# A change to a kernel

A Trainium2 kernel in raw Bass. Each change is traced through the code before it is run; then its result is given, and at the end why.

## The inputs

The reference program's inputs, by name, type and shape:

~~~text
L0_attn_x: float32 [4, 512, 128]
L0_attn_qkv_w: float32 [384, 128]
L0_attn_qkv_b: float32 [384]
L0_attn_proj_w: float32 [128, 128]
L0_attn_proj_b: float32 [128]
L0_attn_rel_emb: float32 [16, 199, 8]
L0_ffn_gate_w: float32 [8, 128]
L0_ffn_w1: float32 [8, 128, 352]
L0_ffn_w2: float32 [8, 352, 128]
L0_ffn_w3: float32 [8, 128, 352]
L0_ffn_sw1: float32 [128, 192]
L0_ffn_sw2: float32 [192, 128]
L0_ffn_sw3: float32 [128, 192]
~~~

## The kernel

This version passes the check below. Parts that the changes do not touch are left out, as marked.

~~~python
from contextlib import ExitStack
import concourse.bass as bass
from concourse import mybir
ALU = mybir.AluOpType
ACT = mybir.ActivationFunctionType
AX = mybir.AxisListType.X
F32 = mybir.dt.float32
F32R = mybir.dt.float32r
BF16 = mybir.dt.bfloat16
P = 128
B, N, D = 4, 512, 128
NT = N // P
E, EH, SH = 8, 352, 192
EPS = 1e-5
H, HD = 16, 8
NJ = H // 4
REACH = 99
NREL = 2 * REACH + 1
RW = NREL + 1
WIN = P + 2 * (REACH + 1)
OFF = P - (REACH + 1)
NEG = -1e8
QW = 232
QL = 32
QP = QL + NREL + QL + 1
ROW = H * QP
QS = P * (ROW + 1)
SCALE = float(1.0 / (8.0 ** 0.5))
def chunks(width):
    return [(c, min(P, width - c)) for c in range(0, width, P)]
EC, SC = chunks(EH), chunks(SH)
XC = [SC] + [EC] * E
UNITS = [(x, c) for x in range(E + 1) for c in range(len(XC[x]))]
NU = len(UNITS)
WUP = SH + E * EH
WUP_AT = [0] + [SH + e * EH for e in range(E)]
WUP_PARTS = [(0, SH)] + [(SH + i * 2 * EH, SH + (i + 1) * 2 * EH) for i in range(E // 2)]
SMALL_AT = [0, E, E + 6, E + 6 + NJ, E + 6 + 2 * NJ, E + 6 + 2 * NJ + E * E]
WIDE_AT = [0, NJ * P, 2 * NJ * P] + [2 * NJ * P + i * D for i in range(1, 5)]
H_BANKS = [(0, 2), (1, 3), (6, 7)]
GATE_STAGES = 7
NSLOT = 5
QT_CHUNKS = [[t for t in (qt - 1, qt, qt + 1) if 0 <= t < NT] for qt in range(NT)]
FIRST, MERGED, LAST, HEADS, BOTH, TAIL = range(6)
TURNS = (1, B - 1, 1, 1, B - 1, 1)
PIECES = 8 * NJ
NR = 2 * NJ
SIDE = [("gate", 0), ("flip", 0), ("v", 0)] + [("proj", i) for i in range(NJ)]
for i in range(NJ):
    SIDE += [("piece", 4 * i + g) for g in range(4)] + [("proj", NJ + i)]
SIDE += [("piece", m) for m in range(4 * NJ, PIECES)]
def merged_order():
    order, k = [], 1
    for u, (xi, c) in enumerate(UNITS):
        order.append(("unit", u))
        if u == 0:
            order.append(("side", 0))
        if u >= 2:
            order.append(("side", k))
            k += 1
        order.append(("hidden", u))
        order += [("split", SIDE[i][1]) for i in (k - 2, k - 1) if u >= 2 and i >= 0 and SIDE[i][0] == "proj"]
        if xi and c:
            order += [("down", (xi - 1, c - 1)), ("side", k)]
            k += 1
    order += [("side", i) for i in range(k, len(SIDE))]
    order += [("down", (E, 0)), ("down", (E, 1))]
    done = [step for n, step in enumerate(order) if step[0] != "split" or step not in order[:n]]
    assert sum(kind == "split" for kind, _ in done) == 2 * NJ
    return done
ORDER = merged_order()
AHEAD = (17, 20)
def on_scalar(section, m):
    return m % 4 != 0 if section == MERGED else m % 2 == 1
def moved(section, m):
    act = sum(on_scalar(section, k) for k in range(m + 1))
    return (m + 1 - act, act)
def rl_slot(n):
    return (n - (NR - NSLOT)) % NSLOT
def side_bank(section, k):
    return 7 - k % 2 if section == MERGED else k % 8
def h_banks(section, u):
    if section == BOTH:
        return (2 * u % 3, (2 * u + 1) % 3)
    return H_BANKS[u % 2] if section == MERGED else H_BANKS[u % 3]
def head_steps(norm_at):
    turns = []
    for n in range(NT * H + 13):
        steps = []
        if n < NT * H:
            steps += [("dot", n), ("score", n)]
        if 0 <= n - 1 < NT * H:
            steps.append(("low", n - 1))
        if 0 <= n - 3 < NT * H:
            steps += [("turn", n - 3), ("exp", n - 3)]
        m = n - 5
        if 0 <= m < NT * H:
            steps.append(("pv", m))
            if m % H == H - 1:
                steps.append(("keep", m // H))
        if m >= H:
            qt = m // H - 1
            if m % H == 0:
                steps.append(("back", qt))
            if m % H == norm_at:
                steps.append(("norm", qt))
            steps += {4: [("oT", qt)], 6: [("proj", qt), ("add", qt)], 7: [("stat", qt)]}.get(m % H, [])
        turns.append([s for s in steps if 0 <= s[1]])
    return turns
STEPS = {HEADS: head_steps(2), BOTH: head_steps(0)}
TURNED = [s for turn in STEPS[HEADS] for s in turn if s[0] in ("turn", "back", "oT", "proj")]
SPARE = 6
def both_order():
    turn = iter(range(len(STEPS[BOTH])))
    order, beside = [], []
    slots = 2 + 2 * NU + NT * (E + 1) - SPARE
    def heads(times=1):
        for _ in range(times):
            i = sum(kind == "heads" for kind, _ in order)
            used = (i + 1) * len(STEPS[BOTH]) // slots > i * len(STEPS[BOTH]) // slots and i < slots
            n = next(turn) if used else None
            order.append(("heads", n))
            order.extend(beside)
            beside.clear()
            order.append(("after", n))
            if n == len(STEPS[BOTH]) - 1:
                order.append(("variances", 0))
                beside.append(("standardize", 0))
    order.append(("flip", 0))
    beside.append(("low_part", 0))
    heads(2)
    for u, (xi, c) in enumerate(UNITS):
        for half in range(2):
            order.append(("up", (u, half)))
            if half:
                beside.append(("hidden", u))
            elif 1 <= u <= GATE_STAGES:
                beside.append(("gating", u - 1))
            heads()
        if xi and c:
            for t in (2 * c - 2, 2 * c - 1):
                order.append(("down", (xi - 1, t)))
                if t == NT - 1:
                    beside.append(("gather", xi - 1))
                heads()
    for t in range(NT):
        order.append(("down", (E, t)))
        if t == NT - 1:
            beside.append(("gather", E))
        heads()
    assert next(turn, None) is None
    return order
BOTH_ORDER = both_order()
def slot(section, kind, n):
    return 6 if section == BOTH else 4 + TURNED.index((kind, n)) % 3
def dot_bank(section, n):
    return 4 + n % 2 if section == BOTH else n % 4
def y_bank(section, xi):
    return 3 if section == BOTH else 4 + xi % 2
def gate_bank(section):
    return 3 if section == BOTH else 7
def flip_bank(section):
    return 2 if section == BOTH else 6
class Count:
    def __init__(self, sem, *pers):
        self.sem, self.pers = sem, pers
    def start(self, b):
        k, turn = b
        return turn * self.pers[k] if k in (MERGED, BOTH) else 0, sum(t * p for t, p in zip(TURNS[:k], self.pers[:k]))
    def before(self, b):
        at, base = self.start(b)
        return at + base
    def at(self, b, n):
        at, base = self.start(b)
        return at + (base + n)
def macaron_kernel(nc, x_d, w1_d, w2_d, w3_d, sw1_d, sw2_d, sw3_d, small_d, wide_d, rel_d, ident_d, out_d,
                   scratch, qk_d, v_d):
    with ExitStack() as ctx:
        def sb(name, shape, dt=F32):
            return ctx.enter_context(nc.sbuf_tensor(name, shape, dt))
        def count(name, *pers):
            return Count(ctx.enter_context(nc.semaphore(name)), *pers)
        def sem(name):
            return ctx.enter_context(nc.semaphore(name))
        bank = ctx.enter_context(nc.psum_tensor("bank", [P, 8, 512], F32))
        w1_hi = sb("w1_hi", [P, WUP], F32R); w1_lo = sb("w1_lo", [P, WUP], F32R)
        w3_hi = sb("w3_hi", [P, WUP], F32R); w3_lo = sb("w3_lo", [P, WUP], F32R)
        w2 = sb("w2", [P, E, len(EC), D]); sw2 = sb("sw2", [P, len(SC), D])
        small = sb("small", [P, E + 6 + 2 * NJ + E * E])
        gate, part, bq, bk, tri = (small[:, c0:c1] for c0, c1 in zip(SMALL_AT, SMALL_AT[1:]))
        tri = tri.rearrange("p (a b) -> p a b", a=E)
        wide = sb("wide", [P, WIDE_AT[-1]])
        wq, wk, wv, wp, bv, bp = (wide[:, c0:c1] for c0, c1 in zip(WIDE_AT, WIDE_AT[1:]))
        wq = wq.rearrange("p (j c) -> p j c", j=NJ); wk = wk.rearrange("p (j c) -> p j c", j=NJ)
        bks = sb("bks", [P, NJ]); bq_lo = sb("bq_lo", [P, NJ]); bk_lo = sb("bk_lo", [P, NJ])
        rel = sb("rel", [P, NJ, RW]); rel_hi = sb("rel_hi", [P, NJ, RW], F32R); relr = sb("relr", [P, NJ, RW], F32R)
        ident = sb("ident", [P, P]);
        mhalf = sb("mhalf", [P, NT])
        x = sb("x", [P, (B + 1) * NT, D])
        stats = sb("stats", [P, NT, 6]); mv = sb("mv", [P, NT, 2]); ve = sb("ve", [P, NT]); rstd = sb("rstd", [P, NT])
        xn = sb("xn", [P, 2, NT, D]); xnT = sb("xnT", [P, N]); xnT2 = sb("xnT2", [P, N]); xhi = sb("xhi", [P, N], F32R); xlo = sb("xlo", [P, N], F32R)
        gmax = sb("gmax", [P, NT]); gl = sb("gl", [P, NT, E]); gp = sb("gp", [P, NT, E]); gsum = sb("gsum", [P, NT])
        ginv = sb("ginv", [P, NT]); above = sb("above", [P, NT, E, E]); level = sb("level", [P, NT, E, E])
        rank = sb("rank", [P, NT, E]); comb = sb("comb", [P, NT, E])
        th = sb("th", [P, 2, N]); hs = sb("hs", [P, 2, N]); gT = sb("gT", [P, 2, len(EC), N]); acc = sb("acc", [P, NT, D])
        hi = sb("hi", [P, 2, N], F32R); lo = sb("lo", [P, 2, N])
        qk = sb("qk", [P, 2 * NJ, N], F32R); v = sb("v", [P, NT, H, HD + 1])
        band = sb("band", [P, max(NSLOT * 4 * 2 * QP, 2 * H * WIN)])
        rl = band[:, 0:NSLOT * 4 * 2 * QP].rearrange("p (n g t r) -> p n g t r", n=NSLOT, g=4, t=2)
        w1 = band[:, 0:WUP]; w3 = band[:, WUP:2 * WUP]
        skew = band[:, 0:2 * H * WIN].rearrange("p (a h w) -> p a h w", a=2, h=H)
        sc = sb("sc", [P, 4, 3 * P]); smax = sb("smax", [P, 4])
        pT = sb("pT", [P, 3, 3 * P])
        oT = sb("oT", [P, N]); orec = sb("orec", [P, H]); on = sb("on", [P, 2, H, HD]); onT = sb("onT", [P, 2, P]); xb = sb("xb", [P, NT, D])
        s_g0 = sem("s_g0"); s_wsh = sem("s_wsh"); s_w = sem("s_w"); s_rp = sem("s_rp"); s_x0 = sem("s_x0"); s_edge = sem("s_edge"); s_wup = sem("s_wup"); s_wdown = sem("s_wdown"); s_whi = sem("s_whi"); s_wlo = sem("s_wlo"); s_x = sem("s_x"); s_cst = sem("s_cst"); s_fill = sem("s_fill"); s_rel = sem("s_rel")
        paced = sem("paced")
        def in_ffn(name, n):
            return count(name, n, n, 0, 0, n, n)
        def in_side(name, n):
            return count(name, 0, n, n, 0, 0, 0)
        def in_heads(name, n):
            return count(name, 0, 0, 0, n, n, 0)
        s_stats = count("s_stats", 2 * NT, 2 * NT, NT, NT, NT, 0); s_mv = count("s_mv", 2 * NT, 2 * NT, NT, NT, NT, 0)
        s_ve = count("s_ve", 2, 2, 1, 1, 1, 0); s_rstd = count("s_rstd", 2, 2, 1, 1, 1, 0)
        s_xn = count("s_xn", 2 * NT, 2 * NT, NT, NT, NT, 0)
        s_tr, s_xnT, s_xhi, s_xlo = (in_ffn(name, 1) for name in ("s_tr", "s_xnT", "s_xhi", "s_xlo"))
        s_tr2 = in_side("s_tr2", 1); s_xnT2 = in_side("s_xnT2", 1)
        s_gate = in_ffn("s_gate", 1); s_gl = in_ffn("s_gl", 2); s_gp = in_ffn("s_gp", 1); s_gv = in_ffn("s_gv", 8)
        s_comb = in_ffn("s_comb", 1)
        s_h, s_th, s_hs, s_g = (in_ffn(name, NU) for name in ("s_h", "s_th", "s_hs", "s_g"))
        s_y = in_ffn("s_y", E + 1); s_acc = in_ffn("s_acc", E + 1)
        s_v = in_side("s_v", 1); s_vb = in_side("s_vb", 1)
        s_p, s_hi, s_lo, s_qk = (in_side(name, 2 * NJ) for name in ("s_p", "s_hi", "s_lo", "s_qk"))
        s_r = in_side("s_r", PIECES)
        s_rl = [count(f"s_rl{i}", 0, moved(MERGED, PIECES - 1)[i], moved(LAST, PIECES - 1)[i], 0, 0, 0) for i in range(2)]
        s_rw = [in_side(f"s_rw{i}", 32 * len(range(i, NR, NSLOT))) for i in range(NSLOT)]
        s_qkvw = sem("s_qkvw"); s_flushed = sem("s_flushed"); s_band = sem("s_band")
        s_tile = [in_heads(f"s_tile{i}", 32) for i in range(NT)]
        s_sk = [in_heads(f"s_sk{i}", 64 * NT // 2) for i in range(2)]
        s_s, s_sc, s_t, s_pT, s_pv = (in_heads(name, NT * H) for name in ("s_s", "s_sc", "s_t", "s_pT", "s_pv"))
        s_low = [in_heads(f"s_low{i}", NT * H // 2) for i in range(2)]
        s_orec, s_on, s_xb, s_ot, s_onT, s_y2, s_x2, s_keep, s_back = (
            in_heads(name, NT) for name in ("s_orec", "s_on", "s_xb", "s_ot", "s_onT", "s_y2", "s_x2", "s_keep", "s_back"))
        s_out = sem("s_out")
        block = ctx.enter_context(nc.Block())
        def hold(eng):
            eng.sem_inc(paced, 1)
        def ffn_row(b):
            return {FIRST: (0, 1, 0), MERGED: (b[1], 1, 1), BOTH: (b[1], -1, B - 1), TAIL: (0, 1, 0)}[b[0]]
        def head_row(b):
            return (b[1], -1, B - 2) if b[0] == BOTH else (0, 1, B - 1)
        def side_row(b):
            return (b[1], 1, 0) if b[0] == MERGED else (0, 1, B - 1)
        def row_ahead(b):
            return (b[1], 1, 2) if b[0] == MERGED else (0, 1, 1)
        def xt(row, t):
            turn, factor, first = row
            return x[:, bass.ds(turn * (factor * NT) + (first * NT + t), 1), :].rearrange("p a d -> p (a d)")
        def left_bank(eng, b, k):
            kind, i = SIDE[k]
            if kind == "piece":
                who = on_scalar(b[0], i)
                eng.wait_ge(s_rl[who].sem, s_rl[who].at(b, moved(b[0], i)[who]))
            elif kind == "proj":
                eng.wait_ge(s_lo.sem, s_lo.at(b, i + 1))
            else:
                read = {"gate": s_gl, "flip": s_xnT2, "v": s_vb}[kind]
                eng.wait_ge(read.sem, read.at(b, 2 if kind == "gate" else 1))
        def scores_window(qt):
            return (REACH + 1 if qt == 0 else 0), (WIN - (REACH + 1) if qt == NT - 1 else WIN)
        def piece(b, k):
            n, g = divmod(SIDE[k][1], 4)
            return (rl[:, rl_slot(n), g, :, QL:QL + NREL],
                    bank[:, side_bank(b[0], k), 0:2 * RW].rearrange("p (t r) -> p t r", t=2)[:, :, 0:NREL])
        def slot_written(eng, b, k):
            n = SIDE[k][1] // 4
            if n >= NSLOT:
                eng.wait_ge(s_rw[n % NSLOT].sem, s_rw[n % NSLOT].at(b, 32))
                hold(eng)
        def scores_of(n):
            lo_c, hi_c = scores_window(n // H)
            return sc[:, n % 4, OFF + lo_c:OFF + hi_c]
        def out_of_reach(i, a):
            rows = slice(32 * a, 32 * a + 32)
            return [skew[rows, i, :, c0:c1] for c0, c1 in ((0, 32 * a), (32 * a + QW, WIN)) if c0 < c1]
        def left_band(eng, i):
            for n in (range(NR - NSLOT, NR - 2), range(NR - 2, NR))[i]:
                eng.wait_ge(s_rw[n % NSLOT].sem, s_rw[n % NSLOT].at((HEADS, 0), 0))
        def fill_band(eng, fill, groups):
            for i in range(2):
                left_band(eng, i)
                for a in groups:
                    for edge in out_of_reach(i, a):
                        fill(edge, NEG).then_inc(s_band, 1)
        @block.sync
        def _(sp):
            def load_x(k, loaded):
                sp.dma_start(x[:, k * NT:(k + 1) * NT, :], x_d[k].rearrange("(t p) d -> p t d", p=P)).then_inc(loaded, 16)
            load_x(0, s_x0)
            sp.dma_start(ident[:], ident_d).then_inc(s_g0, 16)
            sp.dma_start(w1[:, 0:SH], sw1_d).then_inc(s_wsh, 16)
            sp.dma_start(w3[:, 0:SH], sw3_d).then_inc(s_wsh, 16)
            for dst, src in ((w1, w1_d), (w3, w3_d)):
                sp.dma_start(dst[:, SH:].rearrange("p (e h) -> p e h", e=E), src.rearrange("e d h -> d e h")).then_inc(s_wup, 16)
            for c, (r, m) in enumerate(SC):
                sp.dma_start(sw2[0:m, c, :], sw2_d[r:r + m, :]).then_inc(s_wdown, 16)
            for c, (r, m) in enumerate(EC):
                sp.dma_start(w2[0:m, :, c, :], w2_d[:, r:r + m, :].rearrange("e p d -> p e d")).then_inc(s_wdown, 16)
            sp.dma_start(wide[:], wide_d).then_inc(s_w, 16)
            for k in range(1, B):
                load_x(k, s_x)
            sp.sem_inc(s_flushed, 1)
# ... lines 313 to 344 left out
            def load_skew(row, qt):
                turn, factor, first = row
                for a in range(4):
                    src = bass.AP(scratch.tensor, scratch.offset + turn * (factor * NT * QS) + ((first * NT + qt) * QS + 32 * a * (ROW + 1) + QL - 1),
                                  [[ROW, 32], [QP, H], [1, QW]])
                    sp.dma_start(skew[32 * a:32 * a + 32, qt % 2, :, 32 * a:32 * a + QW], src).then_inc(s_sk[qt % 2].sem, 16)
            def load_tile(row, t):
                turn, factor, first = row
                at = bass.ds(turn * factor + first, 1)
                sp.dma_start(qk[:, :, t * P:(t + 1) * P].bitcast(F32),
                             qk_d[at].rearrange("a p (j n) -> (a p) j n", n=N)[:, :, t * P:(t + 1) * P]).then_inc(s_tile[t].sem, 16)
                sp.dma_start(v[:, t].rearrange("p h d -> p (h d)"),
                             v_d[at].rearrange("a p (t f) -> (a p) t f", t=NT)[:, t, :]).then_inc(s_tile[t].sem, 16)
# ... lines 358 to 374 left out
            def put(b):
                sp.wait_ge(s_acc.sem, s_acc.at(b, E + 1))
                hold(sp)
                turn, factor, first = ffn_row(b)
                sp.dma_start(out_d[bass.ds(turn * factor + first, 1)].rearrange("a (t p) d -> p (a t) d", p=P),
                             x[:, bass.ds(turn * (factor * NT) + first * NT, NT), :]).then_inc(s_out, 16)
# ... lines 381 to 397 left out
            def rsqrt(b, l):
                pool.wait_ge(s_ve.sem, s_ve.at(b, l + 1))
                nc.gpsimd.tensor_tensor(rstd[:], ve[:], mhalf[:], ALU.pow).then_inc(s_rstd.sem, 1)
            def low_weights(parts):
                for k in parts:
                    c0, c1 = WUP_PARTS[k]
                    for i, (whole, first, second) in enumerate(((w1, w1_hi, w1_lo), (w3, w3_hi, w3_lo))):
                        pool.wait_ge(s_whi, 2 * k + i + 1)
                        nc.gpsimd.tensor_tensor(second[:, c0:c1], whole[:, c0:c1], first[:, c0:c1].bitcast(F32),
                                                ALU.subtract).then_inc(s_wlo, 1)
# ... lines 408 to 420 left out
            def heads(b):
                for n in range(1, NT * H, 2):
                    pool.wait_ge(s_sc.sem, s_sc.at(b, n + 1))
                    scored = scores_of(n)
                    nc.gpsimd.tensor_tensor(scored, scored, smax[:, n % 4:n % 4 + 1].broadcast_to(scored.shape),
                                            ALU.subtract).then_inc(s_low[1].sem, 1)
# ... lines 427 to 433 left out
            def tile_statistics(b, l, row, t):
                nc.vector.bn_stats(stats[:, t, :], xt(row, t)).then_inc(s_stats.sem, 1)
                dve.wait_ge(s_stats.sem, s_stats.at(b, l * NT + t + 1))
                hold(dve)
                nc.vector.bn_aggr(mv[:, t, :], stats[:, t, :]).then_inc(s_mv.sem, 1)
            def variances(b, l):
                dve.wait_ge(s_mv.sem, s_mv.at(b, l * NT + NT))
                nc.vector.tensor_scalar(ve[:], mv[:, :, 1], EPS, None, ALU.add).then_inc(s_ve.sem, 1)
            def statistics(b, l, row):
                for t in range(NT):
                    nc.vector.bn_stats(stats[:, t, :], xt(row, t)).then_inc(s_stats.sem, 1)
                dve.wait_ge(s_stats.sem, s_stats.at(b, l * NT + NT))
                hold(dve)
                for t in range(NT):
                    nc.vector.bn_aggr(mv[:, t, :], stats[:, t, :]).then_inc(s_mv.sem, 1)
                variances(b, l)
            def standardize(b, l, row, to):
                dve.wait_ge(s_rstd.sem, s_rstd.at(b, l + 1))
                hold(dve)
                for t in range(NT):
                    nc.vector.tensor_scalar(xn[:, to, t, :], xt(row, t), mv[:, t, 0:1],
                                            rstd[:, t:t + 1], ALU.subtract, ALU.mult).then_inc(s_xn.sem, 1)
            def gating(b, stage):
                def done(n):
                    dve.wait_ge(s_gv.sem, s_gv.at(b, n))
# ... lines 459 to 490 left out
            def low_part(b):
                dve.wait_ge(s_xhi.sem, s_xhi.at(b, 1))
                hold(dve)
                dve.wait_ge(s_xnT.sem, s_xnT.at(b, 1))
                nc.vector.tensor_tensor(xlo[:], xnT[:], xhi[:].bitcast(F32), ALU.subtract).then_inc(s_xlo.sem, 1)
            def hidden(b, u):
                xi, c = UNITS[u]
                m = XC[xi][c][1]
                n = u
                dve.wait_ge(s_th.sem, s_th.at(b, n + 1))
                h1, h3 = h_banks(b[0], u)
                nc.vector.scalar_tensor_tensor(hs[0:m, u % 2, :], th[0:m, u % 2, :], 1.0, bank[0:m, h1, :],
                                               ALU.add, ALU.mult).then_inc(s_hs.sem, 1)
                dve.wait_ge(s_hs.sem, s_hs.at(b, n + 1))
                nc.vector.tensor_tensor(gT[0:m, xi % 2, c, :], hs[0:m, u % 2, :], bank[0:m, h3, :],
                                        ALU.mult).then_inc(s_g.sem, 1)
# ... lines 507 to 537 left out
            def ffn(b):
                low_part(b)
                for u in range(NU):
                    unit(b, u)
                gather(b, E - 1)
                gather(b, E)
# ... lines 544 to 575 left out
            def split(b, i):
                dve.wait_ge(s_hi.sem, s_hi.at(b, i + 1))
                hold(dve)
                dve.wait_ge(s_lo.sem, s_lo.at(b, i + 1))
                keep = part[:, 0:1] if i < NJ else part[:, 3:4]
                nc.vector.scalar_tensor_tensor(qk[:, i, :], hi[:, i % 2, :].bitcast(F32), keep, lo[:, i % 2, :], ALU.mult, ALU.add).then_inc(s_qk.sem, 1)
# ... lines 582 to 595 left out
            def lower(b, n):
                dve.wait_ge(s_sc.sem, s_sc.at(b, n + 1))
                scored = scores_of(n)
                nc.vector.tensor_scalar(scored, scored, smax[:, n % 4:n % 4 + 1], None, ALU.subtract).then_inc(s_low[n % 2].sem, 1)
            def normalize(b, qt):
                o = bank[:, slot(b[0], "back", qt), :].rearrange("p (h d) -> p h d", h=H)
                dve.wait_ge(s_back.sem, s_back.at(b, qt + 1))
                nc.vector.reciprocal(orec[:], o[:, :, HD]).then_inc(s_orec.sem, 1)
                dve.wait_ge(s_orec.sem, s_orec.at(b, qt + 1))
                nc.vector.tensor_tensor(on[:, qt % 2], o[:, :, 0:HD], orec[:].unsqueeze(2).broadcast_to([P, H, HD]),
                                        ALU.mult).then_inc(s_on.sem, 1)
            def project(b, qt):
                dve.wait_ge(s_xb.sem, s_xb.at(b, NT))
                hold(dve)
                dve.wait_ge(s_y2.sem, s_y2.at(b, qt + 1))
                hold(dve)
                nc.vector.tensor_tensor(xt(head_row(b), qt), bank[:, slot(b[0], "proj", qt), 0:D],
                                        xb[:, qt, :], ALU.add).then_inc(s_x2.sem, 1)
# ... lines 614 to 696 left out
            def flip(b):
                act.wait_ge(s_tr.sem, s_tr.at(b, 1))
                nc.scalar.copy(xhi[:], bank[:, flip_bank(b[0]), :]).then_inc(s_xhi.sem, 1)
                nc.scalar.copy(xnT[:], bank[:, flip_bank(b[0]), :]).then_inc(s_xnT.sem, 1)
            def unit(b, u):
                xi, c = UNITS[u]
                m = XC[xi][c][1]
                act.wait_ge(s_h.sem, s_h.at(b, u + 1))
                if u >= 2:
                    act.wait_ge(s_hs.sem, s_hs.at(b, u - 1))
                nc.scalar.activation(th[0:m, u % 2, :], bank[0:m, h_banks(b[0], u)[0], :], ACT.Tanh, scale=0.5).then_inc(s_th.sem, 1)
                if u == 1:
                    act.wait_ge(s_gl.sem, s_gl.at(b, 2))
                    nc.scalar.activation(gp[:], gl[:], ACT.Exp).then_inc(s_gp.sem, 1)
            def ffn(b):
                flip(b)
                for u in range(NU):
                    unit(b, u)
# ... lines 715 to 782 left out
            def flip(b):
                for t in range(NT):
                    if b[0] == FIRST:
                        pe.wait_ge(s_xn.sem, s_xn.at(b, t + 1))
                    elif t == 0:
                        pe.wait_ge(s_xn.sem, s_xn.before(b))
                    ins = nc.tensor.transpose(bank[:, flip_bank(b[0]), t * P:(t + 1) * P], xn[:, 0, t, :], ident[:])
                ins.then_inc(s_tr.sem, 1)
# ... lines 791 to 836 left out
            def gates(b, at):
                pe.wait_ge(s_xnT.sem, s_xnT.at(b, 1))
                if b[0] == BOTH:
                    pe.wait_ge(s_acc.sem, s_acc.before(b))
                for t in range(NT):
                    ins = mm(bank[:, at, t * E:(t + 1) * E], xnT[:, t * P:(t + 1) * P], gate[:], start=True, stop=True)
                ins.then_inc(s_gate.sem, 1)
            def ffn(b):
                flip(b)
                pe.wait_ge(s_xhi.sem, s_xhi.at(b, 1))
                hold(pe)
                for u, (xi, c) in enumerate(UNITS):
                    up(b, u)
                    if u == 0:
                        gates(b, gate_bank(b[0]))
                    if xi and c:
                        down(b, xi - 1, range(2 * c - 2, 2 * c))
                down(b, E, range(NT))
# ... lines 855 to 887 left out
            def drain(b):
                for k in range(len(SIDE) - (2 if b[0] == MERGED else 8), len(SIDE)):
                    left_bank(pe, b, k)
                    hold(pe)
# ... lines 892 to 909 left out
            def free_slot(b, kind, n):
                ring = 1 if b[0] == BOTH else 3
                i = TURNED.index((kind, n))
                if i >= ring:
                    was, m = TURNED[i - ring]
                    read = {"turn": s_pT, "back": s_on, "oT": s_onT, "proj": s_x2}[was]
                    pe.wait_ge(read.sem, read.at(b, m + 1))
# ... lines 917 to 993 left out
_OUTS = [((B, N, D), "float32")]
def kernel(**inputs):
# ... lines 996 to 1000 left out
    def copies(w):
        w = w.reshape(NJ, 4, 1, HD, -1)
        return _np.broadcast_to(w, (NJ, 4, 4, HD, w.shape[-1])).reshape(NJ, P, -1)
# ... lines 1004 to 1012 left out
    arrays = {
# ... lines 1014 to 1016 left out
        "bq": copies(bqkv[0])[:, :, 0].T, "bk": copies(bqkv[1])[:, :, 0].T, "bv": _np.tile(bqkv[2], (P, 1)),
        "wp": a["attn_proj_w"].T, "bp": _np.tile(a["attn_proj_b"], (P, 1)),
# ... lines 1019 to 1026 left out
    args = [nc.dram_tensor(f"in_{k}", v.shape, _mybir.dt.from_np(v.dtype), kind="ExternalInput").ap() for k, v in by_name.items()]
    for i, (shape, dtype) in enumerate(_OUTS):
        args.append(nc.dram_tensor(f"out_{i}", shape, _mybir.dt.from_np(_np.dtype(dtype)), kind="ExternalOutput").ap())
    scratch = nc.dram_tensor("scratch", (B * NT * QS,), _mybir.dt.float32, kind="Internal").ap()
    qk = nc.dram_tensor("qk_rows", (B, P, 2 * NJ * N), _mybir.dt.float32, kind="Internal").ap()
    v = nc.dram_tensor("v_rows", (B, P, NT * H * (HD + 1)), _mybir.dt.float32, kind="Internal").ap()
# ... lines 1033 to 1036 left out
~~~

## The check

Each version is built for the chip and then run in the instruction-level simulator with its race detector on. The run must end, and the outputs must be finite and agree with the reference within bounds. A version can fail by a data race, a semaphore race, a deadlock, NaN or inf, wrong values, a read of memory that it has not written, or a refusal by the build. The simulator fills memory that was never written with NaN and refuses most reads of bytes that still belong to an earlier tile.

## Change 1, to the kernel above

~~~diff
--- before.py
+++ after.py
@@ -109,7 +109,7 @@
     return turns
 STEPS = {HEADS: head_steps(2), BOTH: head_steps(0)}
 TURNED = [s for turn in STEPS[HEADS] for s in turn if s[0] in ("turn", "back", "oT", "proj")]
-SPARE = 6
+SPARE = 0
 def both_order():
     turn = iter(range(len(STEPS[BOTH])))
     order, beside = [], []
~~~

### Trace

1. The diff has one hunk: `SPARE = 6` becomes `SPARE = 0`. It enters only `slots = 2 + 2 * NU + NT * (E + 1) - SPARE` inside `both_order()`. No buffer, shape, bank or semaphore declaration changes. What changes is where the `heads` turns, and what follows the last of them, fall in `BOTH_ORDER`.

2. Constants. `SC = chunks(192)` has 2 chunks and `EC = chunks(352)` has 3. `NU = 2 + 8*3 = 26`. Before, `slots = 2 + 52 + 4*9 - 6 = 84`; after, 90. `len(STEPS[BOTH]) = NT * H + 13 = 77`.

3. How many heads slots are really appended? `heads(2)` gives 2. The units give two each, 52. The `down` loop runs for xi = 1..8 and c = 1, 2 with two tiles each: 8*4 = 32. The final loop over t gives 4. The total is 90, numbered i = 0..89. So 90 slots use every call, and 84 left the last six without a turn.

4. Are all 77 turns still emitted? The test is `(i + 1) * 77 // slots > i * 77 // slots`.
   - i = 0: 77//90 = 0, so no turn and n is None.
   - i = 1: 154//90 = 1 against 0, so turn 0.
   - i = 45: 3542//90 = 39 against 3465//90 = 38, so turn 38.
   - i = 89: 6930//90 = 77 against 6853//90 = 76, so turn 76.

   All 77 are consumed, and `assert next(turn, None) is None` holds. The build does not stop there.

5. What happens around the last turn? For n == 76 the body runs `order.append(("heads", n))`, `order.extend(beside)`, `beside.clear()`, `order.append(("after", n))`, then `order.append(("variances", 0))` and `beside.append(("standardize", 0))`. An item put in `beside` reaches `order` only through `order.extend(beside)` in a later heads call.
   Before the change, turn 76 came at i = 83: 84*77//84 = 77 against 83*77//84 = 76. Call i = 84 then flushed `standardize`.
   After it, turn 76 comes at i = 89, the last call. Nothing follows but the assert and `return order`. The assert checks `turn`, not `beside`. `("standardize", 0)` is therefore absent from `BOTH_ORDER`.

6. Is another side item lost the same way? `("gather", E)` is appended at t = 3 before that iteration's `heads()`, so it is flushed at i = 89. `low_part` is flushed at i = 0. Each `hidden` and `gating` has a following call. Only `standardize` is lost.

7. Who depends on it? `standardize` issues four `tensor_scalar` instructions with `.then_inc(s_xn.sem, 1)`. `s_xn` is declared with `2 * NT, 2 * NT, NT, NT, NT, 0`, so each BOTH turn is meant to add 4. PE's `flip` outside FIRST does `pe.wait_ge(s_xn.sem, s_xn.before(b))` at t == 0.
   The value due before BOTH turn 0 is 8 + 7*8 + 4 + 4 = 72, all from the earlier sections, so that wait passes. Before BOTH turn 1, `start` gives 1*4 + 72 = 76. The semaphore remains at 72.

8. Could other increments supply the four? The printed `s_xn` increment is only the one in `standardize`. The loop that walks `BOTH_ORDER` on each engine is not printed, but the order carries exactly this item so that it is called from there. The last item still in the list is `variances`, which increments `s_ve`; Pool's `rsqrt` can then raise `s_rstd`, but neither touches `s_xn`.

9. Can a race be met before that wait? In BOTH turn 0 the same steps run in the same relative order, spaced more widely. `variances` waits on `s_mv` at NT, and the statistics of tile 3 are in turn 76 (m = 71, m % 16 = 7, qt = 3), ahead of it. `project` waits on `s_xb` and `s_y2`. The shared bank 6 is released by `free_slot` with ring 1, which counts reads and not slots. `ve` would be rewritten only late in turn 1, behind attention work that PE, stuck in `flip`, cannot issue. Bodies of `down` and `heads` are partly unprinted; no printed line opens a race here.

10. Forecast: the dropped `("standardize", 0)` is certain on every schedule. `s_xn` stops at 72, PE waits for 76 at the second BOTH turn, and the engines fed by its transposes wait behind it. A hang is expected, ahead of any wrong output.

Verdict before the run: it deadlocks (chance of passing: 3 in 100).

### Result

The version deadlocked.

~~~text
DeadlockException: Deadlock detected!
simulate(): machine quiescent with 16 timeline(s) still parked — deadlock:
  The program has branches, so an instruction said to be still to come may never run.
  Core 0: PE is stuck at I-6472 (Matmult, kernel.py:789): s_xn (Sem119) is 40 and must be >= 44. Everything found on this core that adds to it has run; DVE I-2201 (TensorScalarPtr, kernel.py:454) is the last in program order.
  Core 0: PL is stuck at I-712 (TensorTensor, kernel.py:425): s_sc (Sem161) is 128 and must be >= 130. DVE I-8327 (ISA, kernel.py:593) adds 1 on each pass of its loop, and DVE is stuck in that loop at I-2210; 63 more instructions would add to it.
  Core 0: DV
~~~

## Trying a fix

Steps 5 and 7 found it: `("standardize", 0)` stays in `beside`. With `B - 1` = 3 MERGED turns, step 7's 72 and 76 should be 8 + 24 + 4 + 4 = 40 and 44, PE's numbers for `s_xn`. The cut message's Pool wait follows. A last flush must supply it.

~~~diff
--- before.py
+++ after.py
@@ -149,4 +149,5 @@
             beside.append(("gather", E))
         heads()
+    order.extend(beside)
     assert next(turn, None) is None
     return order
~~~

`standardize` now follows `variances` at the end of each BOTH turn, adding its four to `s_xn` before PE's next `flip`. It also follows `gather` for E and the last `project`, so the wait at `flip` orders more, not less. All 90 slots remain in use. The main risk is a left-out walker that handles this item only between `heads` and `after`, or a fault in later turns that the hang hid. Both look unlikely. Chance of passing: 88 in 100.

The patched version passed the check.

The run confirms that the flush cures the fault, though no chip ran it. `SPARE = 0` stays; the overlap of `standardize` with the last `down` steps is given up. "A last flush must supply it" is too strong: a `heads()` call left after turn 76 would flush it too. The forecast's words on the walker and on the last `project` guessed at left-out lines; the pass shows only that the walker handles the item there.

## Why change 1 failed

The rule comes from the code: an item put in `beside` reaches `order` only if a `heads()` call comes after it. Before the change calls 84 to 89, which took no turn, protected `standardize`. A chip would hang too: the Trainium skill's page "Debugging Trainium Hangs" names an unsatisfiable semaphore wait as a cause.

The trace in hindsight. The forecast was right, and step 5 decided it. Steps 7, 8 and 10 follow the lost item to the wait that hung.

Step 7 is false in "8 + 7*8 + 4 + 4 = 72" and in "76": `B` is 4, so MERGED runs 3 turns, and the values are 8 + 24 + 4 + 4 = 40 and 44. Steps 7 and 10 repeat the error in "remains at 72", "stops at 72" and "waits for 76".

Step 9 is false in "the same steps run in the same relative order": `standardize` is gone from BOTH turn 0, as step 5 says, and attention turns shift against the feed-forward steps, turn 38 moving from call 42 to call 45.

Step 8 left the unprinted loop body open; the message settles that no other increment supplies `s_xn`. Step 9 partly rested on left-out lines; the patched version's pass shows that the new spacing brings no race that the check finds.

To carry over. When a constant moves the last item of a generated schedule, check that every deferred list is flushed after its final append, and that any assert covers that list as well as the iterator. Then compare the lost semaphore increments with the per-turn count declared for the loop.
